# A change to a kernel

A Trainium2 kernel in raw Bass. Each change is traced through the code before it is run; then its result is given, and at the end why.

## The inputs

From the reference program:

~~~python
kernel_name = 'mk_vit_tower_cls_d1_tok_img768_r4_6a9a7d'
~~~

The reference program's inputs, by name, type and shape:

~~~text
x: float32 [32, 3, 84, 84]
cls_tok: float32 [1, 1, 192]
L0_tok_W: float32 [192, 3, 16, 16]
L0_tok_b: float32 [192]
L0_attn_W_attn: float32 [192, 576]
L0_attn_b_attn: float32 [576]
L0_attn_W_proj: float32 [192, 192]
L0_attn_b_proj: float32 [192]
L0_ffn_norm1_w: float32 [192]
L0_ffn_w_qkv: float32 [192, 1152]
L0_ffn_w_out: float32 [768, 192]
L0_ffn_norm2_w: float32 [192]
L0_ffn_w_router: float32 [192, 16]
L0_ffn_w_gate_up: float32 [16, 192, 768]
L0_ffn_w_down: float32 [16, 384, 192]
~~~

## The kernel

This version passes the check below. Parts that the changes do not touch are left out, as marked.

~~~python
from contextlib import ExitStack
import numpy as np
import concourse.bass as bass
from concourse import mybir
F32 = mybir.dt.float32
I32 = mybir.dt.int32
U32 = mybir.dt.uint32
ALU = mybir.AluOpType
ACT = mybir.ActivationFunctionType
AX = mybir.AxisListType
IMAGES, CH, SIDE, PATCH = 32, 3, 84, 16
GRID = SIDE // PATCH
S = GRID * GRID + 1
D = 192
C = 96
PK = CH * PATCH * PATCH // 128
IPT = 4
TILES = IMAGES // IPT
GT = 2
GROUPS = TILES // GT
# ... lines 21 to 24 left out
G, R, HD2 = 3, 4, 64
J = HD2 // 2
# ... lines 27 to 46 stand in the diff
NFIRST = _C["mask1"][0]
_F = {}
_n = 0
for _name, _w in (("bcls", D), ("wpatch", PK * D), ("wqkv1", 2 * 3 * D), ("wproj", 2 * D), ("small", 16),
                  ("bprow", D), ("wqk2", 2 * 5 * 2 * C), ("wv2", 2 * D), ("wout", 6 * D), ("wr", 2 * E),
                  ("w2row", D)):
    _F[_name] = (_n, _w)
    _n += _w
NFRONT = _n
# ... lines 56 to 62 stand in the diff
            return ctx.enter_context(nc.sbuf_tensor(name, shape, dt))
        def sem(name):
            return ctx.enter_context(nc.semaphore(name))
        big = sb("experts", [128, E * (3 * D + 4 * FF)])
        front = sb("front", [128, NFRONT])
        ct = sb("constants", [128, NCONST])
        xt = sb("patches", [128, 2, PK * 128])
        base = sb("embedding_base", [128, D])
        probs2 = sb("probs2", [104, GT * G * IPT * 32])
# ... lines 72 to 80 stand in the diff
        ve = [sb("variance_a", [128, GT]), sb("variance_b", [128, GT])]
        rs = [sb("rstd_a", [128, GT]), sb("rstd_b", [128, GT])]
# ... lines 83 to 87 left out
        ps = [ctx.enter_context(nc.psum_tensor(f"bank{i}", [128, 512], F32)) for i in range(8)]
        def const(name, rows=128):
            a, w = _C[name]
            return ct[0:rows, a:a + w]
        def fview(name, rows=128):
            a, w = _F[name]
            return front[0:rows, a:a + w]
        eye = const("eye")
# ... lines 96 to 107 left out
        arena0 = (E // 2) * 3 * D
        at = [arena0]
        def carve(n, rows=128):
# ... lines 111 to 153 left out
        xt_flat = xt[:, :, :].rearrange("p b n -> p (b n)")
# ... lines 155 to 162 left out
        B = [stage_b(g, 1, probs2[:, :], by_key[:, :], attended2[:, :]) for g in range(GROUPS - 1)]
        B += [stage_b(3, 0, None, front[:, _F["wpatch"][0]:_F["small"][0]], xt_flat)]
        assert at[0] <= set1
        at = [0]
        def over(n, rows=128):
            a = at[0]
# ... lines 169 to 211 stand in the diff
        x_in = [sem(f"x_in{n}") for n in range(4)]
        pads_a = sem("pads_a")
        pads_set, fill_set, filled = sem("pads_set"), sem("fill_set"), sem("filled")
# ... lines 215 to 238 left out
        u_ready = [sem("u_ready_a"), sem("u_ready_b")]
        ut_done, ut_ready = sem("ut_done"), sem("ut_ready")
        v2_done, v2_ready = sem("v2_done"), sem("v2_ready")
# ... lines 242 to 244 left out
        p2_ready = sem("p2_ready")
        pt2_done, pbd_a, pbd_d = sem("pt2_done"), sem("pbd_a"), sem("pbd_d")
# ... lines 247 to 268 stand in the diff
                    last = copy(w.vbd[32 * r:32 * r + 32, :, i, :, r, :],
# ... lines 270 to 281 stand in the diff
        def _(sp):
            def load_x(n):
                if n >= 4:
                    sp.wait_ge(patch_done, n - 1 if n >= 6 else n - 3)
                sp.dma_start(patches(n), xp[n]).then_inc(x_in[n % 4], 16)
            def load_front(name, last, done):
                a, b = _F[name][0], sum(_F[last])
                sp.dma_start(front[:, a:b], fw[:, a:b]).then_inc(done, 16)
# ... lines 290 to 292 left out
            load_x(2)
            load_x(3)
# ... lines 295 to 300 stand in the diff
                    continue
                if g < 3:
                    load_x(2 * g + 2)
                    load_x(2 * g + 3)
# ... lines 305 to 353 stand in the diff
                pool.memset(w.ot2b, 0.0)
                pool.memset(w.pbd, 0.0).then_inc(pads_set, 1)
            def rstd(g, n):
                s = (0, 0, 0, 1)[n]
                pool.wait_ge(ve_ready[n], g + 1)
                pool.tensor_tensor(rs[s][:, :], ve[s][:, :], const("neghalf"), ALU.pow).then_inc(rs_ready[n], 1)
            def a1(g):
                w = A[g]
                rstd(g, 0)
            def a2(g):
# ... lines 364 to 367 left out
                pool.tensor_tensor(w.h, w.h, bprow.unsqueeze(1).to_broadcast([128, GT, D]), ALU.add).then_inc(hb_ready, 1)
            def a8(g):
# ... lines 370 to 372 left out
            def b1(g):
                w = B[g]
                if B[g].s == 0:
                    pool.wait_ge(patch_done, TILES)
                    pool.wait_ge(proj_done, GROUPS)
# ... lines 378 to 382 left out
            def b2(g):
                w = B[g]
                for n in range(5):
                    pool.wait_ge(rope_mul, g * 5 + (n + 1))
                    to = w.kr if n == 0 else w.qr[:, :, :, n - 1, :]
                    pool.tensor_tensor(to, w.tmp[:, n % 2, :, 0], w.tmp[:, n % 2, :, 1], ALU.add).then_inc(rope_add, 1)
                    if n == 0:
                        pool.wait_ge(rope_add, g * 5 + 1)
                        for e in range(2):
                            last = pool.tensor_tensor(
                                w.kbd2[:, e], w.kr[:, e].unsqueeze(2).to_broadcast([C, GI, G, S]),
                                const("group_of_row", C).unsqueeze(1).unsqueeze(3).to_broadcast([C, GI, G, S]),
                                ALU.mult)
                        last.then_inc(kbd2_ready, 1)
            def b6(g):
                w = B[g]
# ... lines 399 to 436 stand in the diff
            act.dma_start(ct[:, NFIRST:], cst[:, NFIRST:]).then_inc(consts_in, 16)
            def a2(g):
                w = A[g]
                act.wait_ge(zt_done, g + 1)
                act.activation(w.fTa, w.ps[1][0:C, :], ACT.Copy).then_inc(zt_ready, 1)
            def a3(g):
# ... lines 443 to 456 left out
            def a4(g):
                w = A[g]
                act.wait_ge(sub_ready[0], g + 1)
                act.activation(w.s3, w.s3, ACT.Exp, scale=HD1 ** -0.5).then_inc(exp_ready[0], 1)
            def a5(g):
                w = A[g]
                act.wait_ge(pt_done, g * 2 + 1)
                act.activation(w.pT[:, 0:512], w.ps[3][:, :], ACT.Copy).then_inc(pt_ready, 1)
                act.wait_ge(pt_done, g * 2 + 2)
                act.activation(w.pT[:, 512:768], w.ps[0][:, 0:256], ACT.Copy).then_inc(pt_ready, 1)
            def a7(g):
# ... lines 468 to 476 left out
                                   accum_out=ms[s][:, t:t + 1]).then_inc(sq_ready[s], 1)
# ... lines 478 to 484 stand in the diff
                w = B[g]
# ... lines 486 to 489 left out
            def b2(g):
                w = B[g]
                act.wait_ge(v2_done, g + 1)
                act.activation(w.v2.rearrange("p t n -> p (t n)"), w.ps[1][:, 0:GT * D], ACT.Copy).then_inc(v2_ready, 1)
            def b3(g):
                w = B[g]
                act.wait_ge(sub_ready[1], g + 1)
                act.activation(w.sc[0:104, :], w.sc[0:104, :], ACT.Exp, scale=HD2 ** -0.5).then_inc(exp_ready[1], 1)
            def b4(g):
                w = B[g]
                act.wait_ge(pads_set, 1 if B[g].s else 2)
                act.wait_ge(pt2_done, g * 2 + 1)
                for i in range(IPT):
                    rows = slice(32 * i, 32 * i + 32)
# ... lines 504 to 506 left out
            def b5(g):
                w = B[g]
                act.wait_ge(pv2_done, g * 3 + 1)
                act.activation(w.ot2a[:, :, 0, :].rearrange("p r (i q) -> p r i q", i=IPT)[:, :, :, 0:S],
                               w.ps[0][:, 0:IPT * R * S].rearrange("p (i r q) -> p r i q", i=IPT, r=R),
                               ACT.Copy).then_inc(ot2_a, 1)
# ... lines 513 to 518 left out
            def b6(g):
                w = B[g]
                squares(w, 1, lambda t: (x2_ready, g * 2 + (t + 1)))
            def b7(g):
# ... lines 523 to 536 stand in the diff
            def silu(j, b):
                act.wait_ge(gate_done, j + 1)
                act.activation(sg[:, b, :], ps[b][:, 0:FF], ACT.Silu).then_inc(sg_ready, 1)
            def copy_h(j, b):
                act.wait_ge(htr_done, j + 1)
                act.activation(hT[:, b, :], ps[4][:, 0:FF], ACT.Copy).then_inc(hT_ready, 1)
# ... lines 543 to 550 left out
            act.wait_ge(eid_ready, 1)
            further = further_pairs(act)
# ... lines 553 to 559 left out
        def _(dve):
            def layer_stats(g, n, src, ready):
# ... lines 562 to 567 left out
                dve.tensor_tensor(mom[:, 2, :], st6[:, :, 2], st6[:, :, 5], ALU.add).then_inc(mom_ready[n], 1)
# ... lines 569 to 608 left out
            dve.tensor_tensor(base[:, :], ps[0][:, 0:D], const("pos"), ALU.add).then_inc(base_ready, 1)
            dve.wait_ge(base_ready, 1)
            def a1(g):
# ... lines 612 to 621 left out
            def a3(g):
# ... lines 623 to 634 left out
            def a4(g):
                w = A[g]
                softmax(g, 0, w, 128)
            def a6(g):
# ... lines 639 to 643 left out
            def a8(g):
# ... lines 645 to 657 left out
            def b2(g):
# ... lines 659 to 669 left out
            def b3(g):
                w = B[g]
                softmax(g, 1, w, 104)
                dve.wait_ge(pads_set, 1 if B[g].s else 2)
# ... lines 674 to 680 left out
            def b4(g):
                w = B[g]
                dve.wait_ge(pt2_done, g * 2 + 2)
                for i in range(IPT):
                    rows = slice(32 * i, 32 * i + 32)
                    last = dve.tensor_copy(w.pbd[rows, 2, :, i, :], w.ps[3][rows, 0:2 * 104].rearrange("p (a n) -> p a n", a=2))
                last.then_inc(pbd_d, 1)
            def b5(g):
                w = B[g]
                dve.wait_ge(pv2_done, g * 3 + 2)
                dve.tensor_copy(w.ot2a[:, :, 1, :].rearrange("p r (i q) -> p r i q", i=IPT)[:, :, :, 0:S],
                                w.ps[1][:, 0:IPT * R * S].rearrange("p (i r q) -> p r i q", i=IPT, r=R)).then_inc(ot2_d, 1)
            def b6(g):
                w = B[g]
                for t in range(GT):
                    dve.wait_ge(wo_done, g * GT + (t + 1))
                    dve.tensor_tensor(w.zB[:, t, :], w.ps[(3, 0)[t]][:, 0:D], w.zB[:, t, :], ALU.add).then_inc(x2_ready, 1)
                mean_square(g, 3)
                for t in range(GT):
                    last = dve.scalar_tensor_tensor(w.u[:, t, :], w.zB[:, t, :], rs[1][:, t:t + 1], w2row,
                                                    ALU.mult, ALU.mult)
                last.then_inc(u_ready[1], 1)
            def b8(g):
# ... lines 704 to 775 stand in the diff
                dve.tensor_tensor(hh[:, b, :], ps[2 + b][:, 0:FF], sg[:, b, :], ALU.mult).then_inc(hh_ready, 1)
            def take(j, b):
                dve.wait_ge(kept, j + 1)
                if not isinstance(j, int):
                    dve.wait_ge(added, j * 16 - 16)
                dve.tensor_copy(gate[:, b:b + 1], held_gate[:, b:b + 1])
                dve.tensor_copy(row[:, b:b + 1], held_row[:, b:b + 1]).then_inc(taken, 1)
            def scaled_y(j, b):
                dve.wait_ge(y_done, j + 1)
                dve.wait_ge(taken, j + 1)
                dve.tensor_scalar(yo[:, b, :], ps[5][:, 0:D], gate[:, b:b + 1], None, ALU.mult).then_inc(y_ready, 1)
# ... lines 787 to 795 left out
            with dve.Fori(1, SLOT_TILES // 2 + 1) as jj:
                with dve.If(jj <= further):
                    dve.wait_ge(taken, jj * 2)
# ... lines 799 to 802 left out
                    dve.wait_ge(taken, jj * 2 + 1)
# ... lines 804 to 810 left out
        def _(pe):
            mm = pe.matmul
# ... lines 813 to 820 left out
            def a1(g):
# ... lines 822 to 831 left out
            def a2(g):
# ... lines 833 to 835 left out
            def a3(g):
# ... lines 837 to 857 left out
            def a4(g):
# ... lines 859 to 869 left out
            def a5(g):
# ... lines 871 to 881 left out
            def a6(g):
# ... lines 883 to 892 left out
            def a7(g):
# ... lines 894 to 896 left out
            def a8(g):
# ... lines 898 to 904 left out
            def b1(g):
                w = B[g]
                pe.wait_ge(u_ready[0], max(g + 1, 2))
                turned(w.ps[0], w.u).then_inc(ut_done, 1)
            def b2(g):
# ... lines 910 to 917 left out
                if g in (1, 2):
                    pe.wait_ge(lg_ready, g)
# ... lines 920 to 927 left out
            def b3(g):
                w = B[g]
# ... lines 930 to 935 stand in the diff
                            last = mm(w.ps[t][0:104, G * S * i:G * S * (i + 1)],
                                      w.qr[:, e, IPT * t + i].rearrange("p r q -> p (r q)"),
                                      w.kbd2[:, e, IPT * t + i].rearrange("p g k -> p (g k)"),
                                      start=(e == 0), stop=(e == 1))
                    last.then_inc(s_done[1], 1)
            def b4(g):
# ... lines 942 to 950 left out
            def b5(g):
# ... lines 952 to 966 left out
            def b6(g):
# ... lines 968 to 975 left out
            def b7(g):
                w = B[g]
                pe.wait_ge(u_ready[1], g + 1)
                turned(w.ps[1], w.u).then_inc(mt_done, 1)
            def b8(g):
# ... lines 981 to 987 left out
            pe.wait_ge(first_in, 16)
# ... lines 989 to 1001 stand in the diff
            def gate_or_up(j, b, e, half, done):
                for k in range(2):
                    last = mm(ps[2 * half + b][:, 0:FF], xT[:, b, 128 * k:128 * k + 128],
# ... lines 1005 to 1012 left out
            def down(j, b, first=False):
# ... lines 1014 to 1017 left out
                for k in range(3):
                    last = mm(ps[5][:, 0:D], hT[:, b, 128 * k:128 * k + 128],
# ... lines 1020 to 1026 stand in the diff
                gate_or_up(j, b, e, 0, gate_done)
                x_turn(1 - b, loads)
                gate_or_up(j, b, e, 1, up_done)
                if prior:
                    down(j - 1, 1 - b, first)
            pe.wait_ge(eid_ready, 1)
# ... lines 1033 to 1039 stand in the diff
                with pe.If(jj <= further):
                    step(jj * 2, 0, jj * 16 + 16)
                    step(jj * 2 + 1, 1, jj * 16 + 32)
# ... lines 1043 to 1045 left out
def table_of_constants():
    t = np.zeros((128, NCONST), np.float32)
    def put(name, a):
        a = np.asarray(a, np.float32)
        at, w = _C[name]
        t[:a.shape[0], at:at + w] = a.reshape(a.shape[0], w)
    row = np.arange(128)
# ... lines 1053 to 1056 left out
    pos = np.sin(angle + np.where(j % 2 == 1, np.float32(np.pi / 2), np.float32(0.0)).astype(np.float32))
# ... lines 1058 to 1067 left out
    f = np.arange(S, dtype=np.float32)[None, :] * inv[row[:C] % J][:, None]
    put("turn", np.stack([np.cos(f), -np.sin(f), np.sin(f), np.cos(f)], 1))
    put("eye", np.eye(128))
# ... lines 1071 to 1090 stand in the diff
           L0_ffn_w_down):
# ... lines 1092 to 1098 left out
    xp = padded.reshape(PK, 128, TILES, 128).transpose(2, 1, 0, 3).reshape(TILES, 128, PK * 128)
    fw = np.zeros((128, NFRONT), np.float32)
    def put(name, a):
        at, w = _F[name]
        fw[:a.shape[0], at:at + w] = a.reshape(a.shape[0], w)
# ... lines 1104 to 1119 left out
    at = _F["small"][0]
    fw[:C, at:at + 8] = cols
    at = _F["bcls"][0]
# ... lines 1123 to 1125 left out
    wgu = f(L0_ffn_w_gate_up).reshape(E, 2, C, 2 * FF)[::-1].transpose(2, 0, 1, 3).reshape(C, -1)
    wdn = f(L0_ffn_w_down).reshape(E, 3, 128, D).transpose(2, 0, 1, 3).reshape(128, -1)
    arrays = {"xp": xp, "fw": fw, "cst": table_of_constants(), "wgu": wgu, "wdn": wdn}
# ... lines 1129 to 1136 stand in the diff
~~~

## The check

Each version is built for the chip and then run in the instruction-level simulator with its race detector on. The run must end, and the outputs must be finite and agree with the reference within bounds. A version can fail by a data race, a semaphore race, a deadlock, NaN or inf, wrong values, a read of memory that it has not written, or a refusal by the build. The simulator fills memory that was never written with NaN and refuses most reads of bytes that still belong to an earlier tile.

## Change 1, to the kernel above

~~~diff
--- before.py
+++ after.py
@@ -27,20 +27,22 @@
 E, FF, TOPK = 16, 384, 2
 TOKENS = IMAGES * S
 SLOT_TILES = (TOPK * TOKENS + E * 127) // 128
-SLOTS = SLOT_TILES * 128
 PADS = (32 - S) * IPT * TILES
-XS_TILES = SLOT_TILES + (TOPK * PADS + 127) // 128
 MOST = (TOKENS + 127) // 128
-W = D + 2
+TABLE_TILES = E * MOST + 1 + (TOPK * PADS + 127) // 128
+LISTED = SLOT_TILES + 2
+RT = TILES // 2
+RANKS = 512 - 2 * RT * E
 LN_EPS, RMS_EPS, MASKED = 1e-5, 1e-6, -1e30
 BESIDE = ((("A", 0), ("A", 1)), (("A", 2), ("B", 0)), (("A", 3), ("B", 1)), (("B", 2), ("B", 3)))
 _C = {}
 _n = 0
-for _name, _w in (("pos", D), ("who", 128), ("eye", 128), ("neghalf", GT), ("number", TILES), ("spare", 1),
+for _name, _w in (("pos", D), ("who", 128), ("eye", 128), ("neghalf", GT), ("number", TILES), ("spare", TABLE_TILES),
                   ("mask1", S), ("mask2", S), ("head_of_row", HC),
                   ("group_of_row", G), ("turn", 4 * S), ("before", 128), ("ones", 128),
-                  ("unrouted", 1), ("trash1", TILES), ("trash2", TILES), ("steps", MOST), ("less", E * E),
-                  ("iota", E), ("slot_iota", SLOT_TILES)):
+                  ("unrouted", 1), ("trash", TOPK * TILES), ("expert_slots", E), ("steps", MOST), ("less", E * E),
+                  ("iota", E), ("tile_iota", LISTED),
+                  ("even_tiles", SLOT_TILES // 2 - 1)):
     _C[_name] = (_n, _w)
     _n += _w
 NCONST = _n
@@ -56,7 +58,7 @@
 GU0 = E * 3 * D
 class Buffers:
     pass
-def build_tower(nc, xp, fw, cst, wgu, wdn, xs, out):
+def build_tower(nc, xp, fw, cst, wgu, wdn, moe_in, slots, out):
     ctx = ExitStack()
     with ctx:
         def sb(name, shape, dt=F32):
@@ -72,9 +74,9 @@
         by_key = sb("probs2_by_key", [128, G * GT * IPT * R * S])
         attended2 = sb("attended2", [128, (R + 2) * GT * 128])
         hsum = sb("residual", [128, TILES, D])
-        mall = sb("moe_in", [128, TILES, W])
         lg = sb("logits", [128, TILES * E])
-        fill = sb("empty_slot", [128, W])
+        zeros = sb("zeros", [128, D])
+        empty = sb("empty_slots", [128, TABLE_TILES, 2])
         st6 = sb("stats", [128, GT, 6])
         mom = sb("moments", [128, 4, GT])
         mean = sb("mean", [128, GT])
@@ -169,43 +171,48 @@
             at[0] += n
             assert at[0] <= NFRONT
             return front[0:rows, a:a + n]
-        xin = over(2 * W).rearrange("p (b n) -> p b n", b=2)
+        tb = over(2 * 2).rearrange("p (b n) -> p b n", b=2)
+        xin = over(2 * D).rearrange("p (b n) -> p b n", b=2)
         xT = over(2 * 2 * 128, C).rearrange("p (b n) -> p b n", b=2)
         sg = over(2 * FF).rearrange("p (b n) -> p b n", b=2)
         hh = over(2 * FF).rearrange("p (b n) -> p b n", b=2)
         hT = over(2 * FF).rearrange("p (b n) -> p b n", b=2)
         yo = over(2 * D).rearrange("p (b n) -> p b n", b=2)
-        mall2 = by_key[:, 0:TILES * W]\
-            .rearrange("p (t n) -> p t n", t=TILES)
         top = sb("top", [128, TILES, 8])
         topi = sb("topi", [128, TILES, 8], U32)
-        topf = sb("topf", [128, TILES, 2])
-        gap = sb("gap", [128, TILES])
-        eg = sb("expgap", [128, TILES])
-        den = sb("den", [128, TILES])
-        rt = xt_flat
-        W8 = TILES * E
-        def table(i):
-            return rt[:, W8 * i:W8 * (i + 1)].rearrange("p (t e) -> p t e", e=E)
-        oh, ohs, cum, rank, pick = [table(0), table(1)], table(2), table(3), table(4), [table(5), table(6)]
-        a = 7 * W8
-        over_step = rt[:, a:a + E * MOST].rearrange("p (e m) -> p e m", e=E)
-        a += E * MOST
-        lessed = rt[:, a:a + E * E].rearrange("p (e f) -> p e f", e=E)
-        assert a + E * E <= 2 * PK * 128
+        topf = sb("topf", [128, TOPK, RT])
+        gap = sb("gap", [128, RT])
+        eg = sb("expgap", [128, RT])
+        den = sb("den", [128, RT])
+        oh = sb("one_hot", [128, TOPK, RT, E])
+        ohs = sb("one_hot_sum", [128, RT, E])
+        cum = sb("cumulated", [128, TILES + 1, E])
+        rank = sb("rank", [128, RT * E])
+        pick = sb("picked", [128, TOPK, RT * E])
+        slot = sb("slot", [128, TOPK * RT])
+        sidx = sb("slot_index", [128, TOPK, TILES], I32)
+        pay = sb("slot_contents", [128, TOPK, TILES, 2])
+        at = [0]
+        def wide(n, rows=128):
+            a = at[0]
+            at[0] += n
+            assert at[0] <= 2 * PK * 128
+            return xt_flat[0:rows, a:a + n]
+        over_step = wide(E * MOST).rearrange("p (e m) -> p e m", e=E)
+        lessed = wide(E * E).rearrange("p (e f) -> p e f", e=E)
+        le = wide(LISTED * E, 1).rearrange("p (j e) -> p j e", e=E)
+        skip = wide(LISTED * E, 1).rearrange("p (j e) -> p j e", e=E)
         cnt = sb("count", [128, E])
         etl = sb("expert_tiles", [128, E])
         est = sb("expert_start", [128, E])
         een = sb("expert_end", [128, E])
+        spare = sb("expert_spare_tiles", [128, E])
         held_gate = sb("held_gate", [128, 2])
         held_row = sb("held_row", [128, 2], I32)
         gate = sb("gate", [128, 2])
         row = sb("row", [128, 2], I32)
-        le = sb("ended", [1, SLOT_TILES, E])
-        ef = sb("expert_f", [1, 2 * SLOT_TILES + 1])
-        ei = sb("expert_of_slot_tile", [1, 2 * SLOT_TILES + 3], I32)
-        slot = [sb("slot1", [128, TILES]), sb("slot2", [128, TILES])]
-        sidx = [sb("scatter1", [128, TILES], I32), sb("scatter2", [128, TILES], I32)]
+        ef = sb("lists_f", [1, 3 * LISTED + 1])
+        ei = sb("lists", [1, 3 * LISTED + 1], I32)
         first_in, consts_in, late_in, early_in = sem("first_in"), sem("consts_in"), sem("late_in"), sem("early_in")
         bias_in = sem("bias_in")
         patch_w_in, attn_w_in, rest_w_in = sem("patch_w_in"), sem("attn_w_in"), sem("rest_w_in")
@@ -247,22 +254,25 @@
         pv2_done = sem("pv2_done")
         ot2_a, ot2_d = sem("ot2_a"), sem("ot2_d")
         wo_done, x2_ready = sem("wo_done"), sem("x2_ready")
-        hsum_ready, mcopy_ready = sem("hsum_ready"), sem("mcopy_ready")
+        hsum_ready = sem("hsum_ready")
+        tokens_out = [sem("tokens_out0"), sem("tokens_out1")]
         mt_done, mt_ready = sem("mt_done"), sem("mt_ready")
         lg_done, lg_ready = sem("lg_done"), sem("lg_ready")
-        r_dve, gap_ready, eg_ready, twice = sem("r_dve"), sem("gap_ready"), sem("eg_ready"), sem("twice")
-        ohs_ready, ranks_done = sem("ohs_ready"), sem("ranks_done")
+        r_dve, gap_ready, eg_ready = sem("r_dve"), sem("gap_ready"), sem("eg_ready")
+        ohs_ready, ranks_done, ranks_read = sem("ohs_ready"), sem("ranks_done"), sem("ranks_read")
         gates_set, idx_ready, eid_ready = sem("gates_set"), sem("idx_ready"), sem("eid_ready")
         scattered, res_out = sem("scattered"), sem("res_out")
-        xs_in = [sem("xs_in0"), sem("xs_in1")]
+        tb_in = [sem("tb_in0"), sem("tb_in1")]
+        gathered = [sem("gathered0"), sem("gathered1")]
         xtr_done, xT_ready = sem("xtr_done"), sem("xT_ready")
         gate_done, up_done, sg_ready, hh_ready = sem("gate_done"), sem("up_done"), sem("sg_ready"), sem("hh_ready")
         htr_done, hT_ready, y_done, y_ready = sem("htr_done"), sem("hT_ready"), sem("y_done"), sem("y_ready")
+        zeros_out = sem("zeros_out")
         kept, taken = sem("kept"), sem("taken")
-        adding, added = sem("adding"), sem("added")
+        moving, added = sem("moving"), sem("added")
         block = ctx.enter_context(nc.Block())
         def further_pairs(eng):
-            return eng.value_load(ei[0:1, 2 * SLOT_TILES:2 * SLOT_TILES + 1], min_val=0, max_val=SLOT_TILES // 2 - 1)
+            return eng.value_load(ei[0:1, 3 * LISTED:3 * LISTED + 1], min_val=0, max_val=SLOT_TILES // 2 - 1)
         def spread_values(copy, w, images, done):
             for i in images:
                 for r in range(4):
@@ -270,12 +280,14 @@
                                 w.ps[0][32 * i:32 * i + 32, 0:GT * D]
                                 .rearrange("p (t g r d) -> p t g r d", t=GT, g=G, r=4)[:, :, :, r, :])
             last.then_inc(done, 1)
-        def stages(a_phases, b_phases):
+        def stages(a_phases, b_phases, routing):
             for (one_stage, one_group), (other_stage, other_group) in BESIDE:
                 phases = {"A": a_phases, "B": b_phases}
-                for one, other in zip(phases[one_stage], phases[other_stage]):
+                for n, (one, other) in enumerate(zip(phases[one_stage], phases[other_stage])):
                     one(one_group)
                     other(other_group)
+                    if other_group == GROUPS - 1 and other_stage == "B" and n + 1 in routing:
+                        routing[n + 1](0)
         def nothing(g):
             pass
         @block.sync
@@ -295,6 +307,12 @@
             load_front("wqkv1", "small", attn_w_in)
             load_front("bprow", "bprow", bias_in)
             lo = (E // 2) * 4 * FF
+            real_rows = moe_in[0:TOKENS, :].rearrange("(t i q) n -> i q t n", i=IPT, q=S)
+            def tokens_to_dram(g):
+                sp.wait_ge(u_ready[1], g + 1)
+                for i in range(IPT):
+                    sp.dma_start(real_rows[i][:, g * GT:g * GT + GT, :],
+                                 B[g].u[32 * i:32 * i + S, :, :]).then_inc(tokens_out[g % 2], 16)
             for g in range(GROUPS):
                 sp.wait_ge(v_done, g + 1)
                 if g == 0:
@@ -305,49 +323,53 @@
                 if g == 1:
                     load_front("wqk2", "w2row", rest_w_in)
                     sp.wait_ge(fill_set, 3)
-                    sp.dma_start(xs.rearrange("(a p) n -> p a n", p=128),
-                                 fill[:, :].unsqueeze(1).to_broadcast([128, XS_TILES, W])).then_inc(filled, 16)
-                    sp.dma_start(out[TOKENS:TOKENS + 128, :], fill[:, 0:D]).then_inc(res_out, 16)
+                    sp.dma_start(slots.rearrange("(p a) n -> p (a n)", p=128),
+                                 empty[:, :, :].rearrange("p a n -> p (a n)")).then_inc(filled, 16)
+                    sp.dma_start(moe_in[TOKENS:TOKENS + 128, :], zeros[:, :]).then_inc(zeros_out, 16)
+                    sp.dma_start(out[TOKENS:TOKENS + 128, :], zeros[:, :]).then_inc(zeros_out, 16)
                 if g == 1:
                     sp.dma_start(big[:, 0:arena0], wdn[:, 0:arena0]).then_inc(early_in, 16)
                 for part in ((), (0, 1), (2, 3), (4, 5))[g]:
                     a, w = lo + part * (lo // 6), lo // 6
                     sp.dma_start(big[0:C, GU0 + a:GU0 + a + w], wgu[:, a:a + w]).then_inc(early_in, 16)
-            sp.wait_ge(lg_ready, GROUPS)
+                if g == 2:
+                    tokens_to_dram(0)
+            for g in range(1, GROUPS):
+                tokens_to_dram(g)
+            dst = out[0:TOKENS, :].rearrange("(t i q) n -> i q t n", i=IPT, q=S)
             sp.wait_ge(hsum_ready, GROUPS)
-            sp.wait_ge(mcopy_ready, GROUPS)
-            sp.dma_start(big[:, arena0:GU0], wdn[:, arena0:GU0]).then_inc(late_in, 16)
-            for part in range(4):
-                a, w = part * (lo // 4), lo // 4
-                sp.dma_start(big[0:C, GU0 + a:GU0 + a + w], wgu[:, a:a + w]).then_inc(late_in, 16)
-            dst = out[0:TOKENS, :].rearrange("(t i q) n -> i q t n", i=IPT, q=S)
             for i in range(IPT):
                 sp.dma_start(dst[i], hsum[32 * i:32 * i + S, :, :]).then_inc(res_out, 16)
             sp.wait_ge(scattered, 16 * TOPK * TILES)
-            def load(j, b):
-                sp.dma_start(xin[:, b, :], xs[bass.ds(j * 128, 128), :]).then_inc(xs_in[b], 16)
-            def reload(j, b):
-                sp.wait_ge(xtr_done, j - 1)
-                sp.wait_ge(kept, j - 1)
-                load(j, b)
-            load(0, 0)
-            load(1, 1)
-            reload(2, 0)
+            sp.wait_ge(filled, 16)
+            def load(j, b, gathers):
+                if gathers is not None:
+                    sp.wait_ge(kept, j - 1)
+                    sp.wait_ge(gathered[b], gathers)
+                place = sp.value_load(ei[0:1, bass.ds(j + 2 * LISTED, 1)], min_val=0, max_val=E * MOST)
+                sp.dma_start(tb[:, b, :], slots[bass.ds(place * 128, 128), :]).then_inc(tb_in[b], 16)
             sp.wait_ge(eid_ready, 1)
+            load(0, 0, None)
+            load(1, 1, None)
+            load(2, 0, 16)
+            load(3, 1, 16)
             further = further_pairs(sp)
             with sp.Fori(1, SLOT_TILES // 2) as jj:
                 with sp.If(jj <= further):
-                    reload(jj * 2 + 1, 1)
-                    reload(jj * 2 + 2, 0)
+                    load(jj * 2 + 2, 0, jj * 16 + 16)
+                    load(jj * 2 + 3, 1, jj * 16 + 16)
         @block.gpsimd
         def _(pool):
-            pool.memset(fill[:, 0:D + 1], 0.0).then_inc(fill_set, 1)
+            pool.memset(zeros[:, :], 0.0).then_inc(fill_set, 1)
+            pool.memset(empty[:, :, :], 0.0).then_inc(fill_set, 1)
             for g in range(2):
                 pool.memset(A[g].vbd, 0.0).then_inc(pads_a, 1)
                 pool.memset(A[g].scp.rearrange("p (h k) -> p h k", k=32)[:, :, S:32], 0.0).then_inc(pads_a, 1)
             pool.wait_ge(first_in, 16)
-            pool.tensor_copy(fill[:, D + 1:W].bitcast(I32), const("spare")).then_inc(fill_set, 1)
-            pool.tensor_copy(mall[:, :, D + 1].bitcast(I32), const("number")).then_inc(fill_set, 1)
+            pool.wait_ge(fill_set, 2)
+            pool.tensor_copy(empty[:, :, 1].bitcast(I32), const("spare")).then_inc(fill_set, 1)
+            for k in range(TOPK):
+                pool.tensor_copy(pay[:, k, :, 1].bitcast(I32), const("number")).then_inc(fill_set, 1)
             def pads(w):
                 pool.memset(w.p2, 0.0)
                 pool.memset(w.ot2a, 0.0)
@@ -399,38 +421,53 @@
                 rstd(g, 3)
                 pool.wait_ge(x2_ready, g * 2 + 2)
                 pool.tensor_tensor(hsum[:, bass.ds(g * GT, GT), :], w.hB, w.zB, ALU.add).then_inc(hsum_ready, 1)
-                pool.wait_ge(u_ready[1], g + 1)
-                pool.tensor_copy(mall[:, bass.ds(g * GT, GT), 0:D], w.u).then_inc(mcopy_ready, 1)
+            def scatter(q):
+                pool.wait_ge(filled, 16)
+                pool.wait_ge(fill_set, 3 + TOPK)
+                pool.wait_ge(gates_set, TOPK * (q + 1))
+                pool.wait_ge(idx_ready, q + 1)
+                for t in range(RT * q, RT * q + RT):
+                    for k in range(TOPK):
+                        pool.indirect_dma_start(slots, bass.IndirectOffsetOnAxis(sidx[:, k, t:t + 1], 0),
+                                                pay[:, k, t, :], None).then_inc(scattered, 16)
             stages([a1, a2, nothing, nothing, nothing, nothing, nothing, a8],
-                   [b1, b2, nothing, nothing, nothing, b6, nothing, nothing])
-            pool.wait_ge(filled, 16)
-            pool.wait_ge(mcopy_ready, GROUPS)
-            pool.wait_ge(fill_set, 3)
-            for k in range(TOPK):
-                pool.wait_ge(gates_set, k + 1)
-                pool.wait_ge(idx_ready, k + 1)
-                if k == 1:
-                    pool.wait_ge(twice, 1)
-                for t in range(TILES):
-                    pool.indirect_dma_start(xs, bass.IndirectOffsetOnAxis(sidx[k][:, t:t + 1], 0),
-                                            (mall, mall2)[k][:, t, :], None).then_inc(scattered, 16)
-            pool.wait_ge(res_out, 16 * (IPT + 1))
+                   [b1, b2, nothing, nothing, nothing, b6, nothing, nothing], {2: scatter})
+            scatter(1)
+            pool.wait_ge(tokens_out[0], 2 * 16 * IPT)
+            pool.wait_ge(tokens_out[1], 2 * 16 * IPT)
+            pool.wait_ge(zeros_out, 32)
+            pool.wait_ge(res_out, 16 * IPT)
             pool.wait_ge(eid_ready, 1)
             further = further_pairs(pool)
+            def gather(j, b, loads):
+                pool.wait_ge(tb_in[b], loads)
+                if not isinstance(j, int) or j >= 2:
+                    pool.wait_ge(xtr_done, j - 1)
+                pool.sem_inc(moving, 1)
+                pool.indirect_dma_start(xin[:, b, :], None, moe_in,
+                                        bass.IndirectOffsetOnAxis(tb[:, b, 1:2].bitcast(I32), 0)
+                                        ).then_inc(gathered[b], 16)
             def add(j, b):
-                if not isinstance(j, int) or j > 0:
-                    pool.wait_ge(added, j * 16)
                 pool.wait_ge(y_ready, j + 1)
-                pool.sem_inc(adding, 1)
+                pool.sem_inc(moving, 1)
                 pool.indirect_dma_start(out, bass.IndirectOffsetOnAxis(row[:, b:b + 1], 0),
                                         yo[:, b, :], None, compute_op=ALU.add).then_inc(added, 16)
-            add(0, 0)
-            add(1, 1)
-            with pool.Fori(1, SLOT_TILES // 2) as jj:
+            def add_pair(jj, between):
+                add(jj * 2 - 2, 0)
+                between()
+                pool.wait_ge(added, jj * 32 - 16)
+                add(jj * 2 - 1, 1)
+                pool.wait_ge(added, jj * 32)
+            gather(0, 0, 16)
+            gather(1, 1, 16)
+            gather(2, 0, 32)
+            gather(3, 1, 32)
+            with pool.Fori(1, SLOT_TILES // 2 + 1) as jj:
                 with pool.If(jj <= further):
-                    add(jj * 2, 0)
-                    add(jj * 2 + 1, 1)
-            pool.wait_ge(added, further * 32 + 32)
+                    gather(jj * 2 + 2, 0, jj * 16 + 32)
+                    add_pair(jj, lambda: gather(jj * 2 + 3, 1, jj * 16 + 32))
+                with pool.If(jj == further + 1):
+                    add_pair(jj, lambda: None)
         @block.scalar
         def _(act):
             act.dma_start(ct[:, 0:NFIRST], cst[:, 0:NFIRST]).then_inc(first_in, 16)
@@ -478,7 +515,7 @@
             def a8(g):
                 w = A[g]
                 if g >= 2:
-                    act.wait_ge(mcopy_ready, g - 1)
+                    act.wait_ge(tokens_out[g % 2], 16 * IPT)
                     act.wait_ge(mt_done, g - 1)
                 squares(w, 0, lambda t: (z_ready[1], g + 1))
             def b1(g):
@@ -523,14 +560,20 @@
                 w = B[g]
                 act.wait_ge(mt_done, g + 1)
                 act.activation(w.fTb, w.ps[1][0:C, :], ACT.Copy).then_inc(mt_ready, 1)
-            stages([nothing, a2, a3, a4, a5, nothing, a7, a8], [b1, b2, b3, b4, b5, b6, b7, nothing])
-            act.wait_ge(mcopy_ready, GROUPS)
-            act.wait_ge(fill_set, 3)
-            act.wait_ge(mt_done, GROUPS)
-            act.activation(mall2[:, :, 0:D], mall[:, :, 0:D], ACT.Copy)
-            act.activation(mall2[:, :, D + 1].bitcast(I32), const("number"), ACT.Copy).then_inc(twice, 1)
-            act.wait_ge(gap_ready, 1)
-            act.activation(eg[:, :], gap[:, :], ACT.Exp).then_inc(eg_ready, 1)
+            def gate_exp(q):
+                act.wait_ge(gap_ready, q + 1)
+                act.activation(eg[:, :], gap[:, :], ACT.Exp).then_inc(eg_ready, 1)
+            stages([nothing, a2, a3, a4, a5, nothing, a7, a8], [b1, b2, b3, b4, b5, b6, b7, nothing], {1: gate_exp})
+            gate_exp(1)
+            act.wait_ge(lg_ready, GROUPS)
+            act.wait_ge(hsum_ready, GROUPS)
+            act.wait_ge(tokens_out[0], 2 * 16 * IPT)
+            act.wait_ge(tokens_out[1], 2 * 16 * IPT)
+            act.dma_start(big[:, arena0:GU0], wdn[:, arena0:GU0]).then_inc(late_in, 16)
+            for part in range(4):
+                w = (E // 2) * FF
+                act.dma_start(big[0:C, GU0 + part * w:GU0 + part * w + w],
+                              wgu[:, part * w:part * w + w]).then_inc(late_in, 16)
             def copy_x(j, b):
                 act.wait_ge(xtr_done, j + 1)
                 act.activation(xT[:, b, :], ps[6][0:C, 0:256], ACT.Copy).then_inc(xT_ready, 1)
@@ -704,72 +747,85 @@
                 w = B[g]
                 dve.wait_ge(lg_done, g + 1)
                 dve.tensor_copy(lg[:, bass.ds(g * (GT * E), GT * E)], w.ps[2][:, 0:GT * E]).then_inc(lg_ready, 1)
-            stages([a1, nothing, a3, a4, nothing, a6, nothing, a8], [nothing, b2, b3, b4, b5, b6, nothing, b8])
             done = [0]
             def then(ins):
                 done[0] += 1
                 ins.then_inc(r_dve, 1)
                 dve.wait_ge(r_dve, done[0])
-            dve.wait_ge(lg_ready, GROUPS)
-            for t in range(TILES):
-                last = dve.max(top[:, t, :], lg[:, t * E:(t + 1) * E])
-            then(last)
-            dve.tensor_tensor(gap[:, :], top[:, :, 1], top[:, :, 0], ALU.subtract).then_inc(gap_ready, 1)
-            for t in range(TILES):
-                last = dve.max_index(topi[:, t, :], top[:, t, :], lg[:, t * E:(t + 1) * E])
-            then(last)
-            then(dve.tensor_scalar(topf[:, :, :], topi[:, :, 0:2], const("unrouted"), None, ALU.add))
-            for k in range(TOPK):
-                last = dve.tensor_tensor(oh[k], const("iota").unsqueeze(1).to_broadcast([128, TILES, E]),
-                                         topf[:, :, k].unsqueeze(2).to_broadcast([128, TILES, E]), ALU.is_equal)
-            then(last)
-            dve.tensor_tensor(ohs, oh[0], oh[1], ALU.add).then_inc(ohs_ready, 1)
-            dve.wait_ge(eg_ready, 1)
-            dve.wait_ge(mcopy_ready, GROUPS)
-            then(dve.tensor_scalar(den[:, :], eg[:, :], 1.0, None, ALU.add))
-            dve.reciprocal(mall[:, :, D], den[:, :]).then_inc(gates_set, 1)
-            dve.wait_ge(gates_set, 1)
-            dve.wait_ge(twice, 1)
-            dve.tensor_tensor(mall2[:, :, D], eg[:, :], mall[:, :, D], ALU.mult).then_inc(gates_set, 1)
-            then(dve.memset(cum[:, 0, :], 0.0))
-            dve.wait_ge(ranks_done, 1)
-            tot = ps[1][:, 0:W8].rearrange("p (t e) -> p t e", e=E)
-            for t in range(1, TILES):
-                then(dve.tensor_tensor(cum[:, t, :], tot[:, t - 1, :], cum[:, t - 1, :], ALU.add))
-            then(dve.tensor_tensor(cnt[:, :], tot[:, TILES - 1, :], cum[:, TILES - 1, :], ALU.add))
+            def choose(q):
+                ts = range(RT * q, RT * q + RT)
+                tiles = slice(RT * q, RT * q + RT)
+                dve.wait_ge(lg_ready, (q + 1) * RT // GT)
+                for t in ts:
+                    last = dve.max(top[:, t, :], lg[:, t * E:(t + 1) * E])
+                then(last)
+                dve.tensor_tensor(gap[:, :], top[:, tiles, 1], top[:, tiles, 0], ALU.subtract).then_inc(gap_ready, 1)
+                for t in ts:
+                    last = dve.max_index(topi[:, t, :], top[:, t, :], lg[:, t * E:(t + 1) * E])
+                then(last)
+                then(dve.tensor_scalar(topf[:, :, :], topi[:, tiles, 0:TOPK].rearrange("p t k -> p k t"),
+                                       const("unrouted"), None, ALU.add))
+                then(dve.tensor_tensor(oh[:, :, :, :].rearrange("p k t e -> p (k t) e"),
+                                       const("iota").unsqueeze(1).to_broadcast([128, TOPK * RT, E]),
+                                       topf[:, :, :].rearrange("p k t -> p (k t)").unsqueeze(2)
+                                       .to_broadcast([128, TOPK * RT, E]), ALU.is_equal))
+                dve.tensor_tensor(ohs[:, :, :], oh[:, 0], oh[:, 1], ALU.add).then_inc(ohs_ready, 1)
+            def place(q):
+                tiles = slice(RT * q, RT * q + RT)
+                dve.wait_ge(eg_ready, q + 1)
+                then(dve.tensor_scalar(den[:, :], eg[:, :], 1.0, None, ALU.add))
+                dve.reciprocal(pay[:, 0, tiles, 0], den[:, :]).then_inc(gates_set, 1)
+                dve.wait_ge(gates_set, TOPK * q + 1)
+                dve.tensor_tensor(pay[:, 1, tiles, 0], eg[:, :], pay[:, 0, tiles, 0], ALU.mult).then_inc(gates_set, 1)
+                if q == 0:
+                    then(dve.tensor_copy(cum[:, 0, :], const("expert_slots")))
+                dve.wait_ge(ranks_done, q + 1)
+                for i in range(RT):
+                    then(dve.tensor_tensor(cum[:, RT * q + i + 1, :], ps[5][:, RANKS + (RT + i) * E:RANKS + (RT + i + 1) * E],
+                                           cum[:, RT * q + i, :], ALU.add))
+                dve.tensor_tensor(rank[:, :], ps[5][:, RANKS:RANKS + RT * E],
+                                  cum[:, tiles, :].rearrange("p t e -> p (t e)"), ALU.add).then_inc(ranks_read, 1)
+                dve.wait_ge(ranks_read, q + 1)
+                then(dve.tensor_tensor(pick[:, :, :], oh[:, :, :, :].rearrange("p k t e -> p k (t e)"),
+                                       rank[:, :].unsqueeze(1).to_broadcast([128, TOPK, RT * E]), ALU.mult))
+                then(dve.tensor_reduce(slot[:, :], pick[:, :, :].rearrange("p k (t e) -> p (k t) e", e=E),
+                                       AX.X, ALU.add))
+                dve.tensor_tensor(sidx[:, :, tiles], slot[:, :].rearrange("p (k t) -> p k t", k=TOPK),
+                                  const("trash").rearrange("p (k t) -> p k t", k=TOPK)[:, :, tiles],
+                                  ALU.add).then_inc(idx_ready, 1)
+            stages([a1, nothing, a3, a4, nothing, a6, nothing, a8], [nothing, b2, b3, b4, b5, b6, nothing, b8],
+                   {1: choose, 2: place})
+            choose(1)
+            place(1)
+            then(dve.tensor_tensor(cnt[:, :], cum[:, TILES, :], const("expert_slots"), ALU.subtract))
             then(dve.tensor_tensor(over_step, cnt[:, :].unsqueeze(2).to_broadcast([128, E, MOST]),
                                    const("steps").unsqueeze(1).to_broadcast([128, E, MOST]), ALU.is_gt))
             then(dve.tensor_reduce(etl[:, :], over_step, AX.X, ALU.add))
-            dve.tensor_tensor(rank, ps[0][:, 0:W8].rearrange("p (t e) -> p t e", e=E), cum, ALU.add)
+            dve.tensor_scalar(spare[:, :], etl[:, :], -1.0, float(MOST), ALU.mult, ALU.add)
             then(dve.tensor_tensor(lessed, etl[:, :].unsqueeze(1).to_broadcast([128, E, E]),
                                    const("less").rearrange("p (a b) -> p a b", a=E), ALU.mult))
             then(dve.tensor_reduce(est[:, :], lessed, AX.X, ALU.add))
-            then(dve.scalar_tensor_tensor(rank, est[:, :].unsqueeze(1).to_broadcast([128, TILES, E]), 128.0, rank,
-                                          ALU.mult, ALU.add))
-            for k in range(TOPK):
-                then(dve.tensor_tensor(pick[k], oh[k], rank, ALU.mult))
-                then(dve.tensor_reduce(slot[k][:, :], pick[k], AX.X, ALU.add))
-                dve.tensor_tensor(sidx[k][:, :], slot[k][:, :], const("trash1" if k == 0 else "trash2"),
-                                  ALU.add).then_inc(idx_ready, 1)
             then(dve.tensor_tensor(een[:, :], est[:, :], etl[:, :], ALU.add))
-            then(dve.tensor_tensor(le[:, :, :], een[0:1, :].unsqueeze(1).to_broadcast([1, SLOT_TILES, E]),
-                                   const("slot_iota", 1).unsqueeze(2).to_broadcast([1, SLOT_TILES, E]), ALU.is_le))
-            e0, e1 = ef[:, 0:SLOT_TILES], ef[:, SLOT_TILES:2 * SLOT_TILES]
-            then(dve.tensor_reduce(e0, le[:, :, :], AX.X, ALU.add))
-            then(dve.tensor_scalar(e0, e0, float(E - 1), None, ALU.min))
+            then(dve.tensor_tensor(le, een[0:1, :].unsqueeze(1).to_broadcast([1, LISTED, E]),
+                                   const("tile_iota", 1).unsqueeze(2).to_broadcast([1, LISTED, E]), ALU.is_le))
+            e0, e1, place_of = [ef[:, LISTED * n:LISTED * n + LISTED] for n in range(3)]
+            dve.tensor_reduce(e0, le, AX.X, ALU.add)
+            then(dve.tensor_tensor(skip, le, spare[0:1, :].unsqueeze(1).to_broadcast([1, LISTED, E]), ALU.mult))
+            then(dve.tensor_reduce(place_of, skip, AX.X, ALU.add))
+            dve.tensor_scalar(e0, e0, float(E - 1), None, ALU.min)
+            then(dve.tensor_tensor(place_of, place_of, const("tile_iota", 1), ALU.add))
+            dve.tensor_scalar(place_of, place_of, float(E * MOST), None, ALU.min)
+            then(dve.tensor_scalar(le[:, 0:SLOT_TILES // 2 - 1, 1], const("even_tiles", 1), een[0:1, E - 1:E], None,
+                                   ALU.is_lt))
+            dve.tensor_reduce(ef[:, 3 * LISTED:], le[:, 0:SLOT_TILES // 2 - 1, 1], AX.X, ALU.add)
             then(dve.tensor_scalar(e1, e0, -1.0, float(E - 1), ALU.mult, ALU.add))
-            then(dve.tensor_scalar(le[:, 0:SLOT_TILES // 2 - 1, 0], const("slot_iota", 1)[:, 1:SLOT_TILES // 2],
-                                   2.0, None, ALU.mult))
-            then(dve.tensor_scalar(le[:, 0:SLOT_TILES // 2 - 1, 1], le[:, 0:SLOT_TILES // 2 - 1, 0], een[0:1, E - 1:E], None,
-                                   ALU.is_lt))
-            then(dve.tensor_reduce(ef[:, 2 * SLOT_TILES:], le[:, 0:SLOT_TILES // 2 - 1, 1], AX.X, ALU.add))
-            dve.tensor_copy(ei[:, 0:2 * SLOT_TILES + 1], ef[:, :]).then_inc(eid_ready, 1)
+            dve.tensor_copy(ei[:, :], ef[:, :]).then_inc(eid_ready, 1)
             dve.wait_ge(eid_ready, 1)
             further = further_pairs(dve)
             def keep(b, loads):
-                dve.wait_ge(xs_in[b], loads)
-                dve.tensor_copy(held_gate[:, b:b + 1], xin[:, b, D:D + 1])
-                dve.tensor_copy(held_row[:, b:b + 1], xin[:, b, D + 1:W].bitcast(I32)).then_inc(kept, 1)
+                dve.wait_ge(tb_in[b], loads)
+                dve.tensor_copy(held_gate[:, b:b + 1], tb[:, b, 0:1])
+                dve.tensor_copy(held_row[:, b:b + 1], tb[:, b, 1:2].bitcast(I32)).then_inc(kept, 1)
             def gated(j, b):
                 dve.wait_ge(up_done, j + 1)
                 dve.wait_ge(sg_ready, j + 1)
@@ -930,6 +986,8 @@
                 pe.wait_ge(rope_add, g * 5 + 5)
                 pe.wait_ge(kbd2_ready, g + 1)
                 pe.wait_ge(v2_ready, g + 1)
+                if g == 2:
+                    pe.wait_ge(ranks_read, 1)
                 for t in range(GT):
                     for i in range(IPT):
                         for e in range(2):
@@ -989,13 +1047,18 @@
             pe.wait_ge(patch_w_in, 16)
             mm(ps[0][:, 0:D], const("who", 2), bcls, start=True, stop=True).then_inc(base_done, 1)
             pe.wait_ge(base_ready, 1)
-            stages([a1, a2, a3, a4, a5, a6, a7, a8], [b1, b2, b3, b4, b5, b6, b7, b8])
-            pe.wait_ge(ohs_ready, 1)
-            flat = rt[:, 2 * W8:3 * W8]
-            mm(ps[0][:, 0:W8], const("before"), flat, start=True, stop=True)
-            mm(ps[1][:, 0:W8], const("ones"), flat, start=True, stop=True).then_inc(ranks_done, 1)
+            def ranks(q):
+                pe.wait_ge(ohs_ready, q + 1)
+                if q == 0:
+                    pe.wait_ge(v2_ready, 3)
+                flat = ohs[:, :, :].rearrange("p t e -> p (t e)")
+                mm(ps[5][:, RANKS:RANKS + RT * E], const("before"), flat, start=True, stop=True)
+                mm(ps[5][:, RANKS + RT * E:RANKS + 2 * RT * E], const("ones"), flat,
+                   start=True, stop=True).then_inc(ranks_done, 1)
+            stages([a1, a2, a3, a4, a5, a6, a7, a8], [b1, b2, b3, b4, b5, b6, b7, b8], {2: ranks})
+            ranks(1)
             def x_turn(b, loads):
-                pe.wait_ge(xs_in[b], loads)
+                pe.wait_ge(gathered[b], loads)
                 for c in range(2):
                     last = pe.transpose(ps[6][0:C, 128 * c:128 * c + 128], xin[:, b, C * c:C * c + C], eye)
                 last.then_inc(xtr_done, 1)
@@ -1020,7 +1083,9 @@
                               big[:, bass.ds(e * (3 * D) + D * k, D)], start=(k == 0), stop=(k == 2))
                 last.then_inc(y_done, 1)
             def step(j, b, loads, prior=True, first=False):
-                e = pe.value_load(ei[0:1, bass.ds(j + SLOT_TILES, 1)], min_val=0, max_val=E - 1)
+                e = pe.value_load(ei[0:1, bass.ds(j + LISTED, 1)], min_val=0, max_val=E - 1)
+                with pe.If(e < E // 2):
+                    pe.wait_ge(late_in, 16 * 5)
                 if prior:
                     h_turn(j - 1, 1 - b)
                 pe.wait_ge(xT_ready, j + 1)
@@ -1033,7 +1098,6 @@
             further = further_pairs(pe)
             x_turn(0, 16)
             pe.wait_ge(early_in, 16 * 7)
-            pe.wait_ge(late_in, 16 * 5)
             step(0, 0, 16, prior=False)
             step(1, 1, 32, first=True)
             with pe.Fori(1, SLOT_TILES // 2 + 1) as jj:
@@ -1071,20 +1135,21 @@
     put("before", row[:, None] < row[None, :])
     put("ones", np.ones((128, 128)))
     put("unrouted", (99.0 * (q >= S))[:, None])
-    trash = np.zeros((128, TILES))
+    trash = np.zeros((128, TOPK, TILES))
     pads = np.flatnonzero(q >= S)
-    trash[pads, :] = SLOTS + np.arange(len(pads) * TILES).reshape(len(pads), TILES)
-    put("trash1", trash)
-    put("trash2", np.where(trash > 0, trash + PADS, 0))
+    trash[pads] = (E * MOST + 1) * 128 + np.arange(TOPK * PADS).reshape(len(pads), TOPK, TILES)
+    put("trash", trash)
+    put("expert_slots", np.broadcast_to(MOST * 128 * np.arange(E), (128, E)))
     put("steps", np.broadcast_to(128.0 * np.arange(MOST), (128, MOST)))
     less = (np.arange(E)[None, :] < np.arange(E)[:, None]).reshape(1, -1)
     put("less", np.broadcast_to(less, (128, E * E)))
     put("iota", np.broadcast_to(np.arange(E), (128, E)))
-    put("slot_iota", np.broadcast_to(np.arange(SLOT_TILES), (128, SLOT_TILES)))
+    put("tile_iota", np.broadcast_to(np.arange(LISTED), (128, LISTED)))
+    put("even_tiles", np.broadcast_to(2 * np.arange(1, SLOT_TILES // 2), (128, SLOT_TILES // 2 - 1)))
     put("neghalf", np.full((128, GT), -0.5))
     put("who", np.stack([(q >= 1) & (q < S), q == 0]))
     put("number", np.arange(TILES)[None, :] * IPT * S + ((row // 32) * S + np.minimum(q, S - 1))[:, None])
-    put("spare", (TOKENS + row)[:, None])
+    put("spare", TOKENS + np.arange(128 * TABLE_TILES).reshape(128, TABLE_TILES) % 128)
     return t
 def kernel(x, cls_tok, L0_tok_W, L0_tok_b, L0_attn_W_attn, L0_attn_b_attn, L0_attn_W_proj, L0_attn_b_proj,
            L0_ffn_norm1_w, L0_ffn_w_qkv, L0_ffn_w_out, L0_ffn_norm2_w, L0_ffn_w_router, L0_ffn_w_gate_up,
@@ -1129,8 +1194,9 @@
     arrays = {n: np.ascontiguousarray(a) for n, a in arrays.items()}
     nc = bacc.Bacc("TRN2", target_bir_lowering=False, num_devices=1)
     args = [nc.dram_tensor(n, a.shape, F32, kind="ExternalInput").ap() for n, a in arrays.items()]
-    xs = nc.dram_tensor("slot_inputs", (XS_TILES * 128, W), F32, kind="Internal").ap()
+    moe_in = nc.dram_tensor("moe_in", (TOKENS + 128, D), F32, kind="Internal").ap()
+    slots = nc.dram_tensor("slots", (TABLE_TILES * 128, 2), F32, kind="Internal").ap()
     out = nc.dram_tensor("out", (TOKENS + 128, D), F32, kind="ExternalOutput").ap()
-    build_tower(nc, *args, xs, out)
+    build_tower(nc, *args, moe_in, slots, out)
     r = run_bass_kernel_spmd(nc, [arrays], core_ids=[0])
     return r.results[0]["out"][:TOKENS].reshape(IMAGES, S, D)
~~~

### Trace

1. The diff, hunk by hunk.
- Constants: `SLOTS`, `XS_TILES` and `W` go; `TABLE_TILES`, `LISTED`, `RT`, `RANKS` come; "spare" widens, and "trash", "expert_slots", "tile_iota" and "even_tiles" are new.
- Arguments: `xs` becomes `moe_in` and `slots`.
- SBUF: `mall` and `fill` go; `zeros`, `empty`, `oh`, `ohs`, `cum`, `rank`, `pick`, `sidx`, `pay` and `tb` come; `wide` overlays `xt_flat`.
- Semaphores: `tokens_out`, `ranks_read`, `tb_in`, `gathered`, `zeros_out`, `moving`.
- `stages` takes `routing` hooks.
- SP: stores tokens per group, fills the tables, loads slot tiles.
- Pool: fills, `scatter(q)`, `gather`, `add_pair`.
- ACT: `gate_exp(q)` and the late weight DMAs.
- DVE: `choose(q)`, `place(q)`, the lists, `keep` from `tb`.
- PE: `ranks(q)` in bank 5, a `ranks_read` wait in `b3`, `x_turn` on `gathered`, a conditional `late_in` wait.
- Host: constants and DRAM tensors.

2. Numbers. TOKENS = 832, MOST = 7, SLOT_TILES = 3696//128 = 28, PADS = 192, TABLE_TILES = 112+1+3 = 116, LISTED = 30, RANKS = 512-128 = 384. Trash rows run from 113·128 for 24·2·8 = 384 rows, ending at 116·128-1, in bounds. "spare" is laid out as p·116+a, which matches `"(p a) n -> p (a n)"`; its values are 832..959, the zero rows of `moe_in` and `out`.

3. Space. Gone per partition: `mall` 1552 floats, `fill` 194, `le` 448, two slot and index pairs. Added: `empty` 232, `zeros` 192, `oh` 128, `ohs` 64, `cum` 144, `rank` 64, `pick` 128, `pay` 128, lists and constants about 300. The total falls. `wide` takes 112+256+480+480 = 1328 of 1536.

4. Fill order. The two memsets raise `fill_set` to 2, `pool.wait_ge(fill_set, 2)` holds the "spare" copy over the memset bytes, and that copy makes 3, which SP awaits. The `pay` copies make 4 and 5, and `scatter` awaits `3 + TOPK`. All increments come from one in-order queue, so 3 has one meaning.

5. Hooks. They fire only for the pair (B2, B3). DVE order is `choose(0)`, b2(2), b2(3), `place(0)`; PE order is b1, b2(2), b2(3), `ranks(0)`, b3(2). `choose(0)` needs `lg_ready` 2, given by b8(1) in the preceding pair. `ranks(0)` needs `ohs_ready` 1, already on its way. `place(0)` needs `eg_ready` 1, from ACT's hook after phase 1, and `ranks_done` 1. Pool's `scatter(0)` sits after its b2(3), so the rope adds that DVE and PE need precede it. No cycle appears.

6. Does bank 5 collide? B2's set seems to put `w.ps[1]` on bank 5 (the mapping line is left out). ACT reads its columns 0:384 in b2(2) and raises `v2_ready` to 3, which `ranks(0)` awaits. Columns 384:512 hold the ranks. The second matmul's start clears written-bits, not data, as the Trainium skill's PSUM page says, and the first product is already complete. The next PE writer there is b3(2), columns 0:312, which has `pe.wait_ge(ranks_read, 1)`; that increment is on the last DVE read of the bank. `ranks(1)` follows `ohs_ready` 2, hence all logits.

7. Reuse between q = 0 and q = 1. `gap` is rewritten by `choose(1)` after `place(0)` awaited `eg_ready` 1. `eg` is rewritten only after `gap_ready` 2, later in DVE order than the reads. `ohs` is rewritten after `ranks_done` 1. `pay` and `sidx` of q = 1 are other tiles than those being scattered.

8. Slot arithmetic. `cum[0]` = 896e, so a slot is 896e plus the rank. Pad rows match no expert, so they take their trash row. In the list, `place_of[j] = j + Σ(7 - etl)` over ended experts, which is 7e + j - est[e]. Past the total it is at least 112 and is clipped to 112, the tile nobody scatters into. Dependent steps go through `then`; the bare instructions (`e0` min and `place_of` min among them) have a `then` after them before their readers.

9. Token stores. `tokens_to_dram(g)` awaits `u_ready[1]` g+1. The `u` reuse is guarded by `act.wait_ge(tokens_out[g % 2], 16 * IPT)`: a8(2) for group 0, a8(3) for group 1, replacing the `mcopy_ready` wait. Groups 0 and 2 share a semaphore, but group 2's store depends on a8(2) having passed. SP reaches `tokens_to_dram(0)` after `load_x(6)` and `load_x(7)`, so A3 is not starved; `tokens_to_dram(1)` needs only v_done 4 and b6(1).

10. Late weights. The waits before these DMAs on SP were `lg_ready`, `hsum_ready`, `mcopy_ready`; ACT now awaits the first two and both `tokens_out` at 128. The five DMAs give 80. `wgu` is stored reversed and PE's `e` is e1 = 15 - e0, so e ≥ 8 uses the early gate/up half, and early down columns 0:`arena0` cover e0 < 8. `pe.If(e < E // 2)` waits for exactly the others. The index line inside `down` is left out.

11. Slot pipeline, SP and Pool. `load(2,0,16)` awaits kept 1 and gathered[0] 16; `load(3,1,16)` awaits kept 2. Trip jj: tile 2jj+2 awaits kept 2jj+1 and gathered[0] 16(jj+1), which is tile 2jj's gather. `gather(2jj+2)` awaits tb_in[0] 16(jj+2), the right count, and xtr_done 2jj+1, so `xin` is free. At jj = 13 the last index is 29 < 30.

12. Can `gather(2jj+3)`, placed between two adds, hang? It needs keep(2jj+1), which follows take(2jj-1), needing added 16(2jj-2). That is add(2jj-3), met by the previous trip's last wait. It also needs xtr_done 2jj+2, from step(2jj), whose gather came a trip earlier. `gather(2jj+2)` before add(2jj-2) needs keep(2jj), after take(2jj-2), which needs added 16(2jj-3), met by the previous trip's last wait. The DVE loop's keep lines are left out, but the printed waits for `taken` 2jj and 2jj+1 fit this order. It closes.

13. Tail. Pool's loop runs jj to 14, so `jj == further + 1` occurs even at further = 13 and adds tiles 2f and 2f+1. One add is in flight at a time, so `added` is unambiguous. No printed wait on `gathered` covers the last gather, tile 2f+3, and nothing printed reads its `xin` afterwards.

14. DRAM. Gathers await all `tokens_out` and `zeros_out` 32; adds also follow `res_out` 64. `load` follows `scattered` 256 and `filled`. The lists are read after `eid_ready` on each printed consumer.

15. Weighing. No unordered access, ambiguous count or wrong index was found. The riskiest new access is the rank matmul into bank 5 in the middle of the stages, closed by `pe.wait_ge(v2_ready, 3)` on one side and `pe.wait_ge(ranks_read, 1)` on the other. Residual risk lies in the left-out bank mapping and DVE loop lines. The forecast is a pass.

Verdict before the run: it passes the check (chance of passing: 80 in 100).

### Result

The version passed the check.

## Why change 1 passed

A near version failed with a data race:

~~~text
RaceCondition: Single-core race (core 0)
READ(experts) without proper synchronization with prior op WRITE(experts) that updates late_in to 32, but this READ only waited on late_in >= 0. The prior op is SDMA packets on HWDGE queue of Activation (qActDynamicHW) engines 0,1,2,3,4,5,6,7,8,9,10,11,12,13,14,15 (#3 on engine 0).
Prior Instruction I-807 : ACT DMACopy out=[dt.float32@experts_set+9216:[[33792, 96], [1, 3072]]] in=[dt.float32@wgu_set:[[24576, 96], [1, 3072]]] queue=qActDynamicHW mode=Copy oob_is_err=True cce_op=AluOpType.bypass single_packet=False ant_dge_precooked=True  update:S[late_in]+=16
[cut]
~~~

From that version to this one (the hunks that bear on the fault; 6 others are left out):

~~~diff
--- before.py
+++ after.py
@@ -1085,5 +1085,5 @@
             def step(j, b, loads, prior=True, first=False):
                 e = pe.value_load(ei[0:1, bass.ds(j + LISTED, 1)], min_val=0, max_val=E - 1)
-                with pe.If(e >= E // 2):
+                with pe.If(e < E // 2):
                     pe.wait_ge(late_in, 16 * 5)
                 if prior:
~~~

The place most easily broken is the split of the expert weights. ACT's five `late_in` DMAs fill down columns from `arena0` up to GU0 and gate/up slots 0 to 7, since `part * w` runs over 4 × 3072 = 12288 columns at 1536 per slot. The rest comes under `early_in`, which PE awaits in full. The list value `e` that PE loads is 15 minus the expert, matching `[::-1]` on `wgu`, so `with pe.If(e < E // 2): pe.wait_ge(late_in, 16 * 5)` waits for exactly the gate/up slots that arrive late. All five DMAs give 80, so that wait has one meaning.

The near version tested `e >= E // 2`. A tile with `e` below 8 then read late slots with no wait. Its message names the DMA at `experts_set+9216`, which is GU0 = 16 × 576, 3072 columns wide: slots 0 and 1, raising `late_in` to 32, against a read that "only waited on late_in >= 0". The reader is cut from the message; it is likely a gate or up matmul.

The deciding rule comes from the message and the code: a read of bytes that a DMA on an HWDGE queue writes needs a wait covering that DMA. The Trainium skill's DMA page agrees that only the full increment shows the data has landed.

On a chip. No chip run of this version is shown, and a pass in the simulator leaves that open.

The trace in hindsight. The forecast was right. Step 10 decided it: "`pe.If(e < E // 2)` waits for exactly the others" is the very predicate the near version inverted. Step 3 is false in one count: "`pay` 128" is 2 × 8 × 2 = 32 floats; the total still falls. The other counts of step 3 hold on recounting. Step 6 rests on the left-out bank mapping, step 10 on the left-out index line in `down`, and step 12 on the left-out keep lines. The pass settles those doubts for the simulator only.

To carry over. When one up-front wait for a group of loads becomes a conditional wait, match the condition, in the index's own orientation (reversed or not), to the slots each DMA writes, for every operand read under it.
